# A change to a kernel

A Trainium2 kernel in raw Bass. Each change is traced through the code before it is run; then its result is given, and at the end why.

## The inputs

The reference program's inputs, by name, type and shape:

~~~text
x: float32 [6250, 256]
src: int32 [206250]
dst: int32 [206250]
edge_attr_16: float32 [206250, 16]
edge_attr_4: float32 [206250, 4]
edge_weight: float32 [206250]
L0_gnn_W_self: float32 [256, 256]
L0_gnn_W_neighbor: float32 [256, 256]
L0_gnn_bias: float32 [256]
L1_gnn_W_up0: float32 [64, 64]
L1_gnn_W_up1: float32 [64, 64]
L1_gnn_M1: float32 [16, 64]
L1_gnn_M2: float32 [64, 64]
L1_gnn_M3: float32 [64, 64]
L1_gnn_M4: float32 [64, 256]
L1_gnn_W_lin0: float32 [64, 64]
L1_gnn_W_lin1: float32 [64, 64]
L1_gnn_Wsc0: float32 [64, 64]
L1_gnn_Wsc1: float32 [64, 64]
L1_gnn_Wc0: float32 [64, 5]
L1_gnn_Wc1: float32 [64, 4]
L1_gnn_WB0: float32 [64, 64]
L1_gnn_WB1: float32 [64, 64]
L1_gnn_gamma0: float32 [64]
L1_gnn_beta0: float32 [64]
L1_gnn_gamma1: float32 [64]
~~~

## The kernel

This version passes the check below. Parts that the changes do not touch are left out, as marked.

~~~python
from contextlib import ExitStack
import concourse.bass as bass
from concourse import mybir
F32 = mybir.dt.float32
I32 = mybir.dt.int32
ALU = mybir.AluOpType
ACT = mybir.ActivationFunctionType
AX_X = mybir.AxisListType.X
ds = bass.ds
P = 128
N = 6250
E = 206250
D = 256
C = 64
R = 16
EPS = 1e-5
G = 4
# ... lines 18 to 26 left out
T = 50
NPAD = T * P
LAST = N - (T - 2) * P
NCH = 5
TC = T // NCH
H = T // 2
HN = H * P
NT = T - 1
BN = 320
assert T == NCH * TC and TC % 2 == 0 and 0 < LAST < P and NT < ROUNDS - 1
assert NU % 2 == 0 and SROWS * 4 == NSC and SC // 2 < ETAIL < SC
def bc(ap, axis, n):
    ap = ap.unsqueeze(axis)
    shape = list(ap.shape)
    shape[axis] = n
    return ap.to_broadcast(shape)
def build(nc, x, src, dst, attr16, attr4, weight, w_self, w_nb, bias, w_up0, w_up1, m1, m2, m3, m4,
# ... lines 44 to 46 left out
    x2_tab = nc.dram_tensor("x2_tab", [NPAD, D], F32).ap()
# ... lines 48 to 70 left out
    def rows(tab, t, n):
        return tab[ds(t * P, n * P), :].rearrange("(t p) d -> p t d", p=P)
    with ExitStack() as ctx:
        def sb(name, shape, dt=F32):
            return ctx.enter_context(nc.sbuf_tensor(name, shape, dt))
        def sem(name):
            return ctx.enter_context(nc.semaphore(name))
        acc = sb("acc", [P, 4, NPAD])
# ... lines 79 to 81 left out
        ones = sb("ones", [P, P])
# ... lines 83 to 95 left out
        gb_sb = sb("gb_sb", [P, 3, C])
# ... lines 97 to 105 left out
        eps_sb = sb("eps_sb", [P, 1])
        small = sb("small", [P, 32])
        ps = ctx.enter_context(nc.psum_tensor("ps", [P, 8, 512], F32))
        X = acc[:, 2:4, :].rearrange("p q n -> p (q n)").rearrange("p (t d) -> p t d", d=D)
# ... lines 110 to 167 left out
        with nc.Block() as block:
            @block.sync
            def _(sp):
# ... lines 171 to 189 left out
                for c in range(NCH):
                    sp.wait_ge(s_h, (c + 1) * TC)
                    sp.dma_start(rows(h_tab, c * TC, TC), h_st[:, c * TC:(c + 1) * TC, :]).then_inc(s_hst, 16)
                    if c == 0:
                        sp.wait_ge(s_fill, 16 * 5)
                        for tab, of in tails:
                            if len(tab.shape) == 1:
                                sp.dma_start(tab[0:ETAIL].unsqueeze(0), of[E0:E].unsqueeze(0)).then_inc(s_tail, 16)
                            else:
                                sp.dma_start(tab[0:ETAIL, :], of[E0:E, :]).then_inc(s_tail, 16)
                sp.wait_ge(s_hst, 16 * NCH)
                sp.wait_ge(s_tail, 16 * 5)
            @block.gpsimd
            def _(pool):
                nc.gpsimd.iota(win_i, pattern=[[1, WU]], base=0, channel_multiplier=0).then_inc(s_id, 1)
                nc.gpsimd.memset(ident[:, :], 0.0).then_inc(s_id, 1)
                nc.gpsimd.memset(ones[:, :], 1.0).then_inc(s_id, 1)
                pool.wait_ge(s_id, 3)
                nc.gpsimd.affine_select(out=ident[:, :], in_=ident[:, :], compare_op=ALU.not_equal, fill=1.0, base=0,
                                        pattern=[[-1, P]], channel_multiplier=1).then_inc(s_id, 1)
                nc.gpsimd.tensor_copy(win[:, :], win_i).then_inc(s_id, 1)
                zeroed = (m4_sb, up_sb, sc_sb, lin_sb, wb_sb)
                for tile in zeroed:
                    nc.gpsimd.memset(tile[:], 0.0).then_inc(s_id, 1)
                pool.wait_ge(s_id, 5 + len(zeroed))
                for to, of in wts2:
                    pool.dma_start(to, of).then_inc(s_wts2, 16)
                nc.gpsimd.memset(acc[:, 0:2, :], 0.0).then_inc(s_acc0, 1)
                pool.wait_ge(s_wts2, 16 * len(wts2))
            @block.scalar
            def _(act):
                act.wait_ge(s_zw, 1)
                for tab, of in tails:
                    flat = tab if len(tab.shape) == 1 else tab.rearrange("e f -> (e f)")
                    n = 1 if len(tab.shape) == 1 else tab.shape[1]
                    fill = neg if tab is dst_tail else cst[:, 0:8].bitcast(I32) if tab is src_tail else cst[:, 0:8 * n]
                    act.dma_start(flat.rearrange("(p f) -> p f", p=P), fill).then_inc(s_fill, 16)
                for to, of in wts:
                    act.dma_start(to, of).then_inc(s_wts, 16)
                for c in range(NCH):
                    t0 = c * TC
                    act.wait_ge(s_ln, c + 1)
                    nc.scalar.activation(rstd[:, t0:t0 + TC], lnt[:, 5, :], ACT.Sqrt, bias=eps_sb[:, 0:1],
                                         scale=1.0 / D).then_inc(s_sq, 1)
                    act.wait_ge(s_nb, c + 1)
                    with act.Fori(0, 2) as i:
                        for m in range(TC // 2):
                            t = i * (TC // 2) + (t0 + m)
                            nc.scalar.activation(row(h_st[:, ds(t, 1), :]), row(X[:, ds(t, 1), :]), ACT.Relu,
                                                 bias=nbias[:, ds(t, 1)], scale=rstd[:, ds(t, 1)]).then_inc(s_h, 1)
                act.wait_ge(s_wts, 16 * len(wts))
            @block.vector
            def _(dve):
                count = [0]
                def step(ins):
                    count[0] += 1
                    ins.then_inc(s_v0, 1)
                    dve.wait_ge(s_v0, count[0])
# ... lines 248 to 254 left out
                for c in range(NCH):
                    t0 = c * TC
                    dve.wait_ge(s_xin[c], 16 * (1 + (c == NCH - 1 and c * TC < T - 2)))
                    with dve.Fori(0, 2) as i:
                        for m in range(TC // 2):
                            t = i * (TC // 2) + (t0 + m)
                            nc.vector.bn_stats(row(mv[:, ds(t, 1), :]), row(X[:, ds(t, 1), :])).then_inc(s_bn, 1)
                    dve.wait_ge(s_bn, t0 + TC)
# ... lines 263 to 272 left out
                nc.vector.tensor_reduce(high, chk_i, AX_X, ALU.max).then_inc(s_v0, 1)
                nc.vector.tensor_reduce(low, chk_i, AX_X, ALU.min).then_inc(s_v0, 1)
                count[0] += 3
                dve.wait_ge(s_v0, count[0])
# ... lines 277 to 286 left out
                nc.vector.tensor_tensor(high_u, high_u, low_u, ALU.add).then_inc(s_v0, 1)
                count[0] += 1
                step(nc.vector.tensor_tensor(bad, bad, low, ALU.add))
                nc.vector.tensor_reduce(small[0:SROWS, 21:22], bad, AX_X, ALU.add).then_inc(s_v0, 1)
                count[0] += 1
                step(nc.vector.tensor_reduce(small[0:SROWS, 20:21], high_u, AX_X, ALU.add))
                nc.vector.tensor_tensor(small[0:SROWS, 20:21], small[0:SROWS, 20:21], small[0:SROWS, 21:22], ALU.add).then_inc(s_chk, 1)
# ... lines 294 to 298 left out
                nc.vector.tensor_scalar(small[:, 24:26], small[:, 22:24], -1.0, 1.0, ALU.mult, ALU.add).then_inc(s_v0, 1)
# ... lines 300 to 305 left out
            def _(pe):
                pe.wait_ge(s_id, 5)
                pe.wait_ge(s_first, 1)
                nc.tensor.matmul(ps[:, 5, 0:NSC], ones[0:1, :], base_f[0:1, :], start=True, stop=True).then_inc(s_bps, 1)
                pe.wait_ge(s_chk, 1)
                nc.tensor.matmul(ps[:, 4, 0:2], ones[0:SROWS, :], small[0:SROWS, 20:22], start=True, stop=True).then_inc(s_cnt, 1)
# ... lines 312 to 329 left out
        def edge_syms(ph):
            return dict(
                idx=[sem(f"idx{ph}_{s}") for s in range(2)],
                edge=[sem(f"edge{ph}_{s}") for s in range(2)],
                rad=[sem(f"rad{ph}_{s}") for s in range(2)],
                rad_used=[sem(f"rad_used{ph}_{s}") for s in range(2)],
                got=[[sem(f"got{ph}_{s}{j}") for j in range(2)] for s in range(2)],
                rel=sem(f"rel{ph}"), eq=sem(f"eq{ph}"),
                hot=[sem(f"hot{ph}_{s}") for s in range(2)],
                summed=[[sem(f"summed{ph}_{s}{j}") for j in range(2)] for s in range(2)],
                added=[sem(f"added{ph}_{j}") for j in range(2)],
                base=sem(f"base{ph}"),
# ... lines 342 to 346 left out
        def load_units(sp, layer, S, edge_views, rad_of, rad_to, edge_used, load_tile=None):
# ... lines 348 to 400 left out
        def hot_steps(dve, S, u, use, s, layer):
            def step_rel():
                dve.wait_ge(S["edge"][s], use * 32 + 32)
                base = (bc(base_f[:, ds(u * 2, 1)], 2, G).to_broadcast([P, 2, G]), bc(base_f[:, ds(u * 2, 2)], 2, G))[layer]
                nc.vector.tensor_tensor(rel.rearrange("p (j g) -> p j g", j=2), dsti[:, s, :].rearrange("p (j g) -> p j g", j=2),
                                        base, ALU.subtract).then_inc(S["rel"], 1)
            def step_eq(gu):
# ... lines 408 to 411 left out
                nc.vector.tensor_tensor(to, bc(win[:, 0:w], 1, 8), bc(rel, 2, w), ALU.is_equal).then_inc(S["eq"], 1)
            def step_hot(gu):
                dve.wait_ge(S["eq"], gu + 1)
                if layer == 0:
                    dve.wait_ge(S["summed"][s][1], use)
                    nc.vector.tensor_tensor(hot_u[:, s, :, :], eq_u, bc(wgt[:, s, :], 2, WU), ALU.mult).then_inc(S["hot"][s], 1)
# ... lines 418 to 424 left out
        def set_base(dve, S, layer, pz):
            w = float((WU, W)[layer])
            nc.vector.tensor_scalar(base_f[:, :], base_f[:, :], w, None, ALU.add).then_inc(S["base"], 1)
            nc.vector.tensor_scalar(base_i[:, :], base_i[:, :], w, None, ALU.add).then_inc(S["base"], 1)
            dve.wait_ge(S["base"], pz * 2 + 4)
        def first_base(dve, S, layer):
            nc.vector.tensor_scalar(base_f[:, :], base0_f[:, :], small[:, 24 + layer:25 + layer], None, ALU.mult).then_inc(S["base"], 1)
            dve.wait_ge(S["base"], 1)
            nc.vector.tensor_copy(base_i[:, :], base_f[0:1, :]).then_inc(S["base"], 1)
            dve.wait_ge(S["base"], 2)
# ... lines 435 to 444 left out
        with nc.Block() as block:
            @block.sync
            def _(sp):
                def load_tile(k, pz):
                    sp.wait_ge(tile_x1, pz * NT + k)
                    if isinstance(k, int):
                        sp.dma_start(xt_in[0:LAST, :], x[k * P:N, :]).then_inc(tile_in, 16)
                    else:
                        sp.dma_start(xt_in, x[ds(k * P, P), :]).then_inc(tile_in, 16)
                    sp.dma_start(ht_in, h_tab[ds(k * P, P), :]).then_inc(tile_in, 16)
                load_units(sp, 0, S, ((dsti, dst_u), (wgt, w_u)), lambda u: unit_of(a16_u, u),
                           lambda s: attr[:, s, :].rearrange("p (j n) -> p j n", j=2), [S["hot"]], load_tile)
            @block.gpsimd
            def _(pool):
                gather_units(pool, 0, S, h_tab, S["summed"], 2)
            @block.vector
            def _(dve):
                first_base(dve, S, 0)
                with dve.Fori(0, passes(dve, 0)) as pz:
# ... lines 464 to 466 left out
                    def unit(k, s, last=False, tile=False):
# ... lines 468 to 475 left out
                        nc.vector.tensor_tensor(to, to, ps[:, 6 + s, 0:2 * WU].rearrange("p (h w) -> p h w", h=2),
                                                ALU.add).then_inc(S["added"][s], 1)
                        if tile:
                            done = pz * NT + k
                            if s == 0:
                                dve.wait_ge(tile_tp, done + 1)
                                dve.wait_ge(tile_self, done)
                                nc.vector.tensor_copy(hT, ps[:, 4, 0:D]).then_inc(tile_ht, 1)
                            else:
                                dve.wait_ge(tile_self, done + 1)
                                nc.vector.tensor_tensor(row(X[:, ds(k, 1), :]), xt_in, ps[:, 5, 0:D], ALU.add).then_inc(tile_x1, 1)
# ... lines 487 to 503 left out
            def _(pe):
# ... lines 505 to 519 left out
                def tile_part(k, s):
                    done = pz * NT + k
                    if s == 0:
                        pe.wait_ge(tile_in, done * 32 + 32)
                        pe.wait_ge(tile_ht, done)
# ... lines 525 to 527 left out
                    else:
                        pe.wait_ge(tile_ht, done + 1)
                        pe.wait_ge(tile_x1, done)
                        nc.tensor.matmul(ps[:, 5, 0:D], ones[0:1, :], bias_sb[:, :], start=True, stop=False)
                        for b in range(2):
                            mm = nc.tensor.matmul(ps[:, 5, 0:D], hT[:, b * P:(b + 1) * P], ws_sb[:, b, :], start=False, stop=(b == 1))
# ... lines 534 to 565 left out
            @block.scalar
            def _(act):
                with act.Fori(0, passes(act, 0)) as pz:
                    with act.Fori(0, ROUNDS) as k:
                        for s in range(2):
                            use = pz * ROUNDS + k
                            gu = pz * NU + k * 2 + s
                            act.wait_ge(z1_ready, gu + 1)
                            act.wait_ge(z2_ready, gu)
                            nc.scalar.activation(r1, ps[:, 1, :], ACT.Silu).then_inc(r1_ready, 1)
                            act.wait_ge(z2_ready, gu + 1)
                            act.wait_ge(z3_ready, gu)
                            nc.scalar.activation(r2, ps[:, 2, :], ACT.Silu).then_inc(r2_ready, 1)
                            act.wait_ge(z3_ready, gu + 1)
                            act.wait_ge(r3_stored[s], use * 16)
                            nc.scalar.activation(r3[:, s, :], ps[:, 3, :], ACT.Silu).then_inc(r3_ready, 1)
                            act.wait_ge(r3_ready, gu + 1)
                            act.dma_start(r3_tab[ds(k * 2 + s, 1), :, :].rearrange("o p n -> (o p) n"), r3[:, s, :]).then_inc(r3_stored[s], 16)
                    for s in range(2):
                        act.wait_ge(r3_stored[s], pz * (16 * ROUNDS) + 16 * ROUNDS)
        t_clr = sem("t_clr")
        t_agg = sem("t_agg")
        t_x2 = sem("t_x2")
        t_bn, t_v, t_ln, t_sq, t_nb = (sem(n) for n in ("t_bn", "t_v", "t_ln", "t_sq", "t_nb"))
        t_h = sem("t_h")
        t_tp = sem("t_tp")
        t_ht = sem("t_ht")
# ... lines 593 to 599 stand in the diff
        def flat(ap):
            return ap.rearrange("p t d -> p (t d)")
        with nc.Block() as block:
            def store(sp, c):
                sp.wait_ge(t_ht, (c + 1) * PC)
                sp.dma_start(h2t_tab[:, c * TC * D:(c + 1) * TC * D],
                             h2t[:, c % 2].rearrange("p t d -> p (t d)")).then_inc(t_st[0][c % 2], 16)
                sp.wait_ge(t_up, (c + 1) * PC)
                sp.dma_start(rows(up_tab, c * TC, TC), ups[:, c % 2]).then_inc(t_st[1][c % 2], 16)
            @block.sync
# ... lines 610 to 623 stand in the diff
                    for n in range(PC):
                        pair = c * PC + n
                        if pair >= 2:
                            pe.wait_ge(t_x2, pair - 1)
                        for half in range(2):
                            for k in range(2):
                                mm = nc.tensor.matmul(ps[:, pair % 2, half * D:(half + 1) * D],
                                                      acc[:, k, ds((pair * 2 + half) * P, P)], wn_sb[:, k, :],
                                                      start=(k == 0), stop=(k == 1))
                        mm.then_inc(t_agg, 1)
                neighbors(0)
                for c in range(NCH):
                    if c + 1 < NCH:
                        neighbors(c + 1)
                    for n in range(PC + 1):
                        if n < PC:
                            pair = c * PC + n
                            pe.wait_ge(t_h, pair * 4 + 4)
# ... lines 642 to 657 left out
            @block.vector
            def _(dve):
                count = [0]
                def step(ins):
                    count[0] += 1
                    ins.then_inc(t_v, 1)
                    dve.wait_ge(t_v, count[0])
                nc.vector.memset(X[:, T - 1, :], 0.0).then_inc(t_clr, 1)
                nc.vector.memset(small[:, 0:1], 0.0).then_inc(t_clr, 1)
                dve.wait_ge(t_clr, 2)
                nc.vector.memset(small[0:LAST, 0:1], 1.0).then_inc(t_clr, 1)
                dve.wait_ge(t_clr, 3)
                nc.vector.tensor_scalar(X[:, T - 2, :], X[:, T - 2, :], small[:, 0:1], None, ALU.mult).then_inc(t_clr, 1)
                nc.vector.tensor_scalar(m4_sb[:, :, 2, :], m4_sb[:, :, 2, :], 3.0 ** -0.5, None, ALU.mult).then_inc(t_clr, 1)
                dve.wait_ge(t_clr, 5)
                def x2_of(c):
                    for n in range(PC + 1):
                        if n < PC:
                            pair = c * PC + n
                            dve.wait_ge(t_agg, pair + 1)
                            xt = flat(X[:, 2 * pair:2 * pair + 2, :])
                            nc.vector.tensor_tensor(xt, xt, ps[:, pair % 2, :], ALU.add).then_inc(t_x2, 1)
                        if n >= 1:
                            pair = c * PC + n - 1
                            dve.wait_ge(t_x2, pair + 1)
                            for t in (2 * pair, 2 * pair + 1):
                                nc.vector.bn_stats(mv[:, t, :], X[:, t, :]).then_inc(t_bn, 1)
                    dve.wait_ge(t_bn, (c + 1) * TC)
                    if c >= 1:
                        dve.wait_ge(t_nb, c)
                    ln_stats(c, step, t_ln)
# ... lines 689 to 695 left out
                for c in range(NCH + 1):
                    if c < NCH:
                        x2_of(c)
                        dve.wait_ge(t_sq, c + 1)
                        ln_scale(c, step, t_nb)
                    if c >= 1:
                        ups_of(c - 1)
            @block.scalar
            def _(act):
                def deviation(c):
                    act.wait_ge(t_ln, c + 1)
                    nc.scalar.activation(rstd[:, c * TC:(c + 1) * TC], lnt[:, 5, :], ACT.Sqrt, bias=eps_sb[:, 0:1],
                                         scale=1.0 / D).then_inc(t_sq, 1)
                deviation(0)
                for c in range(NCH):
                    t0 = c * TC
                    act.wait_ge(t_nb, c + 1)
                    if c >= 2:
                        act.wait_ge(t_tp, (c - 1) * PC)
                    for i in range(TC):
                        xt, ht = X[:, t0 + i, :], h2p[:, c % 2, i, :]
                        how = dict(bias=nbias[:, t0 + i:t0 + i + 1], scale=rstd[:, t0 + i:t0 + i + 1])
                        nc.scalar.activation(ht[:, 0:C], xt[:, 0:C], ACT.Relu, **how).then_inc(t_h, 1)
                        nc.scalar.activation(ht[:, C:D].rearrange("p (v c) -> p c v", v=3),
                                             xt[:, C:D].rearrange("p (c v) -> p c v", v=3), ACT.Relu, **how).then_inc(t_h, 1)
                    if c + 1 < NCH:
                        deviation(c + 1)
                    if c >= 2:
                        act.wait_ge(t_st[0][c % 2], 16 * (c // 2))
                        act.wait_ge(t_up_ps, (c - 1) * PC)
                    for n in range(PC):
                        pair = c * PC + n
# ... lines 728 to 734 stand in the diff
        scaled = [[sem(f"scaled{s}{j}") for j in range(2)] for s in range(2)]
        y_part = sem("y_part")
        y_ready = [sem(f"y_ready{j}") for j in range(2)]
        add_below = sem("add_below")
        with nc.Block() as block:
            @block.sync
            def _(sp):
                load_units(sp, 1, S3, ((dsti, dst_u), (sh, a4_u)),
                           lambda u: r3_tab[ds(u, 1), :, :].rearrange("o p n -> (o p) n"), lambda s: r3[:, s, :],
                           [S3["hot"], [scaled[s][1] for s in range(2)]])
            @block.gpsimd
            def _(pool):
                gather_units(pool, 1, S3, up_tab, prods, 3)
            @block.scalar
            def _(act):
                with act.Fori(0, passes(act, 1)) as pz:
                    act.wait_ge(S3["fresh"], pz)
                    with act.Fori(0, ROUNDS) as k:
                        for s in range(2):
                            for j in range(2):
                                use, gu = pz * ROUNDS + k, pz * NU + k * 2 + s
                                if j == 0:
                                    act.wait_ge(S3["edge"][s], use * 32 + 32)
                                act.wait_ge(S3["got"][s][j], k * (16 * G) + 16 * G)
                                act.wait_ge(y_ready[j], gu)
                                for g in range(G):
                                    q = j * G + g
                                    for v in range(3):
                                        a = 4 * q + v + 1
                                        last = nc.scalar.activation(x1s[:, j, v, g, :], rows_g[:, s, q, (v + 1) * C:(v + 2) * C],
                                                                    ACT.Copy, scale=sh[:, s, a:a + 1])
                                last.then_inc(scaled[s][j], 1)
                    act.sem_inc(S3["settled"], 1)
            @block.tensor
            def _(pe):
                def radial(s, j, use):
# ... lines 771 to 773 left out
                    for g in range(G):
                        n = 2 * j + g // 2
                        mm = nc.tensor.matmul(ps[:, 2 * j + g // 2, (g % 2) * D:(g % 2 + 1) * D], r3[:, s, n * P:(n + 1) * P],
# ... lines 777 to 792 left out
                with pe.Fori(0, passes(pe, 1)) as pz:
# ... lines 794 to 801 left out
                    for s in range(2):
                        for j in range(2):
                            use, gu = pz * ROUNDS + (ROUNDS - 1), pz * NU + (NU - 2 + s)
                            if (s, j) != (1, 1):
                                s1, j1 = (s, 1) if j == 0 else (1 - s, 0)
                                radial(s1, j1, use + (s if j else 0))
# ... lines 808 to 816 stand in the diff
                        t = ps[:, 2 * j:2 * j + 2, :].rearrange("p a (g b c) -> p (a g) b c", g=2, b=4)
                        up = rows_g[:, s, j * G:(j + 1) * G, :].rearrange("p g (b c) -> p g b c", b=4)
                        to = prod[:, j, :, :, :]
                        dve.wait_ge(scaled[s][j], use + 1)
                        dve.wait_ge(prods[(s + 1 - j) % 2][1 - j], use + (s if j == 0 else 1))
                        nc.vector.tensor_tensor(y, x1s[:, j, 0], x1s[:, j, 1], ALU.add).then_inc(y_part, 1)
# ... lines 823 to 825 left out
                        nc.vector.tensor_tensor(to[:, :, 0:6:5, :], t[:, :, 0:2, :], bc(up[:, :, 0, :], 2, 2), ALU.mult)
                        dve.wait_ge(y_part, gu * 2 + (j + 1))
                        nc.vector.tensor_tensor(y, y, x1s[:, j, 2], ALU.add).then_inc(y_ready[j], 1)
                        nc.vector.tensor_tensor(to[:, :, 1:4, :], bc(t[:, :, 3, :], 2, 3), up[:, :, 1:4, :], ALU.mult)
                        dve.wait_ge(y_ready[j], gu + 1)
                        nc.vector.tensor_tensor(to[:, :, 4, :], t[:, :, 2, :], y, ALU.mult).then_inc(prods[s][j], 1)
                    def add_window(u, use, gu, s, j):
                        b = dve.value_load(base_i[0:1, ds(u * 2 + j, 1)], min_val=0, max_val=N - 1)
# ... lines 834 to 836 left out
                        below, m0, both = acc[C:P, 0:3, ds(b, W)], acc[0:C, 1, ds(b, W)], acc[:, 0:3:2, ds(b, W)]
                        nc.vector.tensor_tensor(below, below, sums[C:P, 0:3, :], ALU.add).then_inc(add_below, 1)
                        nc.vector.tensor_tensor(m0, m0, sums[0:C, 3, :], ALU.add)
                        dve.wait_ge(add_below, gu * 2 + (j + 1))
                        nc.vector.tensor_tensor(both, both, sums[:, 4:6, :], ALU.add).then_inc(S3["added"][j], 1)
# ... lines 842 to 870 left out
        X2 = work[:, 0:T * D].rearrange("p (t d) -> p t d", d=D)
        spare = work[:, T * D:]
        el = [mlp, spare]
        a0 = [e[:, 0:BN] for e in el]
        sq = [e[:, BN:4 * BN].rearrange("p (v n) -> p v n", v=3) for e in el]
        hu = [e[:, 4 * BN:5 * BN] for e in el]
        hw = [e[:, 5 * BN:6 * BN] for e in el]
        hp = [e[:, 6 * BN:7 * BN] for e in el]
        h2s = mlp[:, 0:4 * D].rearrange("p (s h d) -> p s h d", s=2, h=2)
        osq = spare[:, 0:12 * C].rearrange("p (s h d) -> p s h d", s=2, h=2)
        tot = mlp[:, 4 * D:4 * D + 8 * C].rearrange("p (h d) -> p h d", h=2)
        par = mlp[:, 1536:1536 + 2 * C].rearrange("p (a c) -> p a c", a=2)
        mean = mlp[:, 1664:1664 + C]
        stat = mlp[:, 1728:1728 + 2 * C].rearrange("p (a c) -> p a c", a=2)
        scl = mlp[:, 1856:1856 + D].rearrange("p (q c) -> p q c", q=4)
        O = acc[:, :, HN:].rearrange("p q (t h c) -> p q t h c", t=H, h=2)
        O0 = acc[:, 0, HN:].rearrange("p (n c) -> p n c", c=C)
        xsq = acc[:, 1, 0:HN]
        NB = HN // BN
        TH = H // NCH
        u_x2 = sem("u_x2")
# ... lines 892 to 898 stand in the diff
        u_ad = [sem(f"u_ad{s}") for s in range(2)]
        u_z = sem("u_z")
        u_v = sem("u_v")
        u_par = sem("u_par")
        u_mean = sem("u_mean")
        u_xc = sem("u_xc")
        u_xsq = sem("u_xsq")
        u_var = sem("u_var")
# ... lines 907 to 912 stand in the diff
            @block.sync
            def _(sp):
                sp.dma_start(X2, rows(x2_tab, 0, T)).then_inc(u_x2, 16)
# ... lines 916 to 922 stand in the diff
                load(H - 1, H // 2, 0)
# ... lines 924 to 929 stand in the diff
                        if m > 0:
                            stores += 1
                            sp.dma_start(out[t * P:(t + m) * P, :].rearrange("(t p) d -> p t d", p=P), X2[:, t:t + m, :]).then_inc(u_out, 16)
                sp.dma_start(out[(T - 2) * P:N, :], X2[0:LAST, T - 2, :]).then_inc(u_out, 16)
                sp.wait_ge(u_out, 16 * stores)
            @block.gpsimd
            def _(pool):
                pool.wait_ge(u_x2, 16)
                nc.gpsimd.tensor_tensor(X2[:, :, 0:C], X2[:, :, 0:C], bc(gb_sb[:, 1, :], 1, T), ALU.add).then_inc(u_beta, 1)
            @block.tensor
            def _(pe):
# ... lines 941 to 954 stand in the diff
                    for q in range(4):
                        nc.tensor.matmul(o[:, :, q * C:(q + 1) * C], acc[:, q, ds(i * P, P)], wb_sb[:, min(q, 1), :],
                                         start=(q == 0), stop=False)
                    pe.wait_ge(u_h2[s], k * 16 + 16)
                    for h in range(2):
                        for b in range(2):
                            mm = nc.tensor.matmul(o[:, h, b * P:(b + 1) * P], h2s[:, s, h, b * P:(b + 1) * P], sc_sb[:, b, :],
                                                  start=False, stop=(h == 1 and b == 1))
                    mm.then_inc(u_o[s], 1)
                for k in range(H // 2):
                    for s in range(2):
                        pair(k * 2 + s, k, s)
                pair(H - 1, H // 2, 0)
# ... lines 968 to 987 stand in the diff
                    act.wait_ge(u_ad[s], k * 2)
                    nc.scalar.activation(osq[:, s, :, :], ps[:, s, :].rearrange("p (h d) -> p h d", h=2)[:, :, C:D],
                                         ACT.Square).then_inc(u_cp[s], 1)
                    nc.scalar.activation(O[:, :, ds(i, 1), :, :].rearrange("p q o h c -> p (q o) h c"), o, ACT.Copy).then_inc(u_cp[s], 1)
                with act.Fori(0, H // 2) as k:
# ... lines 993 to 1030 stand in the diff
                    dve.wait_ge(u_cp[s], k * 2 + 2)
                    dve.wait_ge(u_ad[1 - s], k * 2 + 2 * s)
                    nc.vector.tensor_tensor(tot[:, :, 0:C], tot[:, :, 0:C],
                                            O[:, 0, ds(i, 1), :, :].rearrange("p o h c -> p (o h) c"), ALU.add).then_inc(u_ad[s], 1)
                    nc.vector.tensor_tensor(tot[:, :, C:D], tot[:, :, C:D], osq[:, s, :, :], ALU.add).then_inc(u_ad[s], 1)
                with dve.Fori(0, H // 2) as k:
                    for s in range(2):
                        pair(k * 2 + s, k, s)
                pair(H - 1, H // 2, 0)
                dve.wait_ge(u_ad[0], 2 * (H // 2) + 2)
                dve.wait_ge(u_cp[0], 2 * (H // 2) + 2)
                dve.wait_ge(u_cp[1], 2 * (H // 2))
                count = [0]
                def step(ins):
                    count[0] += 1
                    ins.then_inc(u_v, 1)
# ... lines 1047 to 1080 stand in the diff
        ("w_lin0", "L1_gnn_W_lin0"), ("w_lin1", "L1_gnn_W_lin1"), ("w_sc0", "L1_gnn_Wsc0"), ("w_sc1", "L1_gnn_Wsc1"),
        ("wc0", "L1_gnn_Wc0"), ("wc1", "L1_gnn_Wc1"), ("w_b0", "L1_gnn_WB0"), ("w_b1", "L1_gnn_WB1"),
        ("gamma0", "L1_gnn_gamma0"), ("beta0", "L1_gnn_beta0"), ("gamma1", "L1_gnn_gamma1"))
def kernel(**inputs):
# ... lines 1085 to 1093 left out
    args["out"] = nc.dram_tensor("out_0", (N, D), F32, kind="ExternalOutput").ap()
# ... lines 1095 to 1097 left out
~~~

## The check

Each version is built for the chip and then run in the instruction-level simulator with its race detector on. The run must end, and the outputs must be finite and agree with the reference within bounds. A version can fail by a data race, a semaphore race, a deadlock, NaN or inf, wrong values, a read of memory that it has not written, or a refusal by the build. The simulator fills memory that was never written with NaN and refuses most reads of bytes that still belong to an earlier tile.

## Change 1, to the kernel above

~~~diff
--- before.py
+++ after.py
@@ -593,7 +593,9 @@
         t_up_ps = sem("t_up_ps")
         t_up = sem("t_up")
         t_st = [[sem(f"t_st{i}{s}") for s in range(2)] for i in range(2)]
-        t_x2st = sem("t_x2st")
+        t_x2st = [sem(f"t_x2st{i}") for i in range(2)]
+        CH = -(-(T // 2) // TC)
+        s_clear = sem("s_clear")
         stage = work[:, :].rearrange("p (a s t d) -> p a s t d", a=3, s=2, t=TC)
         h2p, h2t, ups = stage[:, 0], stage[:, 1], stage[:, 2]
         PC = TC // 2
@@ -610,14 +612,23 @@
             def _(sp):
                 for c in range(NCH):
                     sp.wait_ge(t_x2, (c + 1) * PC)
-                    sp.dma_start(rows(x2_tab, c * TC, TC), X[:, c * TC:(c + 1) * TC, :]).then_inc(t_x2st, 16)
+                    sp.dma_start(rows(x2_tab, c * TC, TC), X[:, c * TC:(c + 1) * TC, :]).then_inc(t_x2st[c >= CH], 16)
                     if c >= 1:
                         store(sp, c - 1)
                 store(sp, NCH - 1)
-                sp.wait_ge(t_x2st, 16 * NCH)
+                sp.wait_ge(t_x2st[0], 16 * CH)
+                sp.wait_ge(t_x2st[1], 16 * (NCH - CH))
                 for i in range(2):
                     for s in range(2):
                         sp.wait_ge(t_st[i][s], 16 * ((NCH + 1 - s) // 2))
+            @block.gpsimd
+            def _(pool):
+                pool.wait_ge(t_nb, CH)
+                pool.wait_ge(t_h, 2 * TC * CH)
+                pool.wait_ge(t_x2st[0], 16 * CH)
+                nc.gpsimd.memset(acc[:, 2, :], 0.0).then_inc(s_clear, 1)
+                pool.wait_ge(t_agg, T // 2)
+                nc.gpsimd.memset(acc[:, 0:2, :], 0.0).then_inc(s_clear, 1)
             @block.tensor
             def _(pe):
                 def neighbors(c):
@@ -728,7 +739,6 @@
                         act.wait_ge(t_tp, pair + 1)
                         nc.scalar.activation(flat(h2t[:, c % 2, 2 * n:2 * n + 2, :]), ps[:, 2 + pair % 2, :], ACT.Copy).then_inc(t_ht, 1)
         S3 = edge_syms(3)
-        s_clear = sem("s_clear")
         t_ready = [[sem(f"t_ready{s}{j}") for j in range(2)] for s in range(2)]
         S3["rad_used"] = [t_ready[s][1] for s in range(2)]
         prods = [[sem(f"prods{s}{j}") for j in range(2)] for s in range(2)]
@@ -808,9 +818,7 @@
                             sums(s, j, use, gu)
             @block.vector
             def _(dve):
-                nc.vector.memset(acc[:, 0:3, :], 0.0).then_inc(s_clear, 1)
                 first_base(dve, S3, 1)
-                dve.wait_ge(s_clear, 1)
                 with dve.Fori(0, passes(dve, 1)) as pz:
                     dve.wait_ge(S3["fresh"], pz)
                     def products(s, j, k, use, gu):
@@ -892,7 +900,7 @@
         u_beta = sem("u_beta")
         u_lin = [sem(f"u_lin{s}") for s in range(2)]
         u_in = [sem(f"u_in{s}") for s in range(2)]
-        u_el = sem("u_el")
+        u_el = [sem(f"u_el{s}") for s in range(2)]
         u_h2 = [sem(f"u_h2{s}") for s in range(2)]
         u_o = [sem(f"u_o{s}") for s in range(2)]
         u_cp = [sem(f"u_cp{s}") for s in range(2)]
@@ -907,6 +915,7 @@
         u_st = sem("u_st")
         u_rt = sem("u_rt")
         u_fin = sem("u_fin")
+        u_fin1 = sem("u_fin1")
         u_out = sem("u_out")
         h2v = h2t_tab.rearrange("p (h t d) -> p h t d", h=2, d=D)
         with nc.Block() as block:
@@ -916,7 +925,8 @@
                 def load(i, k, s):
                     sp.wait_ge(u_o[s], k)
                     sp.dma_start(h2s[:, s, :, :], h2v[:, :, ds(i, 1), :].rearrange("p h o d -> p (h o) d")).then_inc(u_h2[s], 16)
-                sp.wait_ge(u_el, 9 * NB)
+                for s in range(2):
+                    sp.wait_ge(u_el[s], 9 * NB // 2)
                 with sp.Fori(0, H // 2) as k:
                     for s in range(2):
                         load(k * 2 + s, k, s)
@@ -924,6 +934,7 @@
                 stores = 1
                 for n in range(NCH):
                     for h in range(2):
+                        sp.wait_ge(u_fin1, 2 * n + h + 1)
                         sp.wait_ge(u_fin, 2 * n + h + 1)
                         t = h * H + n * TH
                         m = min(TH, T - 2 - t)
@@ -941,14 +952,15 @@
                 with pe.Fori(0, NB // 2) as k:
                     for s in range(2):
                         n = (k * 2 + s) * BN
-                        pe.wait_ge(u_el, k * 18)
+                        pe.wait_ge(u_el[s], k * 9)
                         for q, parts in enumerate((((0, 0), (1, 0)), ((0, 1),), ((1, 1), (2, 2)), ((2, 1),))):
                             for h in range(2):
                                 for b, wl in parts:
                                     mm = nc.tensor.matmul(ps[:, 4 * s + q, 0:BN], lin_sb[:, wl, h, :], acc[:, b, ds(n + h * HN, BN)],
                                                           start=(h == 0 and (b, wl) == parts[0]), stop=(h == 1 and (b, wl) == parts[-1]))
                         mm.then_inc(u_lin[s], 1)
-                pe.wait_ge(u_el, 9 * NB)
+                for s in range(2):
+                    pe.wait_ge(u_el[s], 9 * NB // 2)
                 def pair(i, k, s):
                     o = ps[:, s, :].rearrange("p (h d) -> p h d", h=2)
                     pe.wait_ge(u_cp[s], k * 2)
@@ -968,20 +980,23 @@
                 pe.wait_ge(u_par, 1)
                 nc.tensor.matmul(ps[:, 4, 0:C], ones[:, :], par[:, 0, :], start=True, stop=True).then_inc(u_mean, 1)
                 pe.wait_ge(u_par, 2)
-                nc.tensor.matmul(ps[:, 5, 0:2 * C], ones[:, :], par.rearrange("p a c -> p (a c)"), start=True, stop=True).then_inc(u_var, 1)
+                nc.tensor.matmul(ps[:, 5, 0:C], ones[:, :], par[:, 1, :], start=True, stop=True).then_inc(u_var, 1)
+                pe.wait_ge(u_par, 3)
+                nc.tensor.matmul(ps[:, 6, 0:C], ones[:, :], par[:, 0, :], start=True, stop=True).then_inc(u_var, 1)
             @block.scalar
             def _(act):
                 with act.Fori(0, NB // 2) as k:
                     for s in range(2):
                         act.wait_ge(u_lin[s], k + 1)
-                        act.wait_ge(u_el, k * 18)
+                        act.wait_ge(u_el[s], k * 9)
                         b = 4 * s
                         for to, col in ((hu[s], (3, 1)), (hp[s], (7, 6)), (hw[s], (4, 2))):
                             nc.scalar.activation(to, ps[:, b, 0:BN], ACT.Identity, scale=wc_sb[:, col[0]:col[0] + 1],
                                                  bias=wc_sb[:, col[1]:col[1] + 1]).then_inc(u_in[s], 1)
                         nc.scalar.activation(a0[s], ps[:, b, 0:BN], ACT.Copy).then_inc(u_in[s], 1)
                         nc.scalar.activation(sq[s], ps[:, b + 1:b + 4, 0:BN], ACT.Square).then_inc(u_in[s], 1)
-                act.wait_ge(u_el, 9 * NB)
+                for s in range(2):
+                    act.wait_ge(u_el[s], 9 * NB // 2)
                 def pair(i, k, s):
                     o = ps[:, s, :].rearrange("p (h q c) -> p q h c", h=2, q=4)
                     act.wait_ge(u_o[s], k + 1)
@@ -993,38 +1008,41 @@
                     for s in range(2):
                         pair(k * 2 + s, k, s)
                 pair(H - 1, H // 2, 0)
+                act.wait_ge(u_st, 1)
+                nc.scalar.activation(stat[:, 1, :], stat[:, 1, :], ACT.Sqrt, bias=eps_sb[:, 0:1]).then_inc(u_rt, 1)
                 act.wait_ge(u_xc, 1)
                 nc.scalar.activation(xsq, acc[:, 0, HN:], ACT.Square).then_inc(u_xsq, 1)
-                act.wait_ge(u_st, 1)
-                nc.scalar.activation(stat, stat, ACT.Sqrt, bias=eps_sb[:, 0:1]).then_inc(u_rt, 1)
+                act.wait_ge(u_st, 2)
+                nc.scalar.activation(stat[:, 0, :], stat[:, 0, :], ACT.Sqrt, bias=eps_sb[:, 0:1]).then_inc(u_rt, 1)
             @block.vector
             def _(dve):
                 with dve.Fori(0, NB // 2) as k:
                     for s in range(2):
-                        b, base = 4 * s, k * 18 + 9 * s
+                        b = 4 * s
                         L = ds((k * 2 + s) * BN, BN)
                         def after(m):
-                            dve.wait_ge(u_el, base + m)
+                            dve.wait_ge(u_el[s], k * 9 + m)
                         dve.wait_ge(u_in[s], k * 5 + 5)
                         vv, gq = sq[s][:, 0, :], sq[s][:, 1, :]
-                        nc.vector.tensor_tensor(vv, vv, sq[s][:, 1, :], ALU.add).then_inc(u_el, 1)
-                        nc.vector.tensor_tensor(hu[s], hu[s], a0[s], ALU.mult).then_inc(u_el, 1)
-                        nc.vector.tensor_tensor(hp[s], hp[s], a0[s], ALU.mult).then_inc(u_el, 1)
+                        nc.vector.tensor_tensor(vv, vv, sq[s][:, 1, :], ALU.add).then_inc(u_el[s], 1)
+                        nc.vector.tensor_tensor(hu[s], hu[s], a0[s], ALU.mult).then_inc(u_el[s], 1)
+                        nc.vector.tensor_tensor(hp[s], hp[s], a0[s], ALU.mult).then_inc(u_el[s], 1)
                         after(1)
-                        nc.vector.tensor_tensor(vv, vv, sq[s][:, 2, :], ALU.add).then_inc(u_el, 1)
+                        nc.vector.tensor_tensor(vv, vv, sq[s][:, 2, :], ALU.add).then_inc(u_el[s], 1)
                         after(2)
                         nc.vector.scalar_tensor_tensor(out=hu[s], in0=hu[s], scalar=wc_sb[:, 0:1], in1=a0[s],
-                                                       op0=ALU.add, op1=ALU.mult).then_inc(u_el, 1)
+                                                       op0=ALU.add, op1=ALU.mult).then_inc(u_el[s], 1)
                         after(4)
-                        nc.vector.tensor_tensor(hw[s], hw[s], vv, ALU.mult).then_inc(u_el, 1)
+                        nc.vector.tensor_tensor(hw[s], hw[s], vv, ALU.mult).then_inc(u_el[s], 1)
                         nc.vector.scalar_tensor_tensor(out=gq, in0=vv, scalar=wc_sb[:, 8:9], in1=hp[s],
-                                                       op0=ALU.mult, op1=ALU.add).then_inc(u_el, 1)
+                                                       op0=ALU.mult, op1=ALU.add).then_inc(u_el[s], 1)
                         after(6)
-                        nc.vector.tensor_tensor(acc[:, 0, L], hu[s], hw[s], ALU.add).then_inc(u_el, 1)
+                        nc.vector.tensor_tensor(acc[:, 0, L], hu[s], hw[s], ALU.add).then_inc(u_el[s], 1)
                         after(7)
                         nc.vector.scalar_tensor_tensor(out=acc[:, 1:4, L], in0=bc(gq, 1, 3), scalar=wc_sb[:, 5:6],
-                                                       in1=ps[:, b + 1:b + 4, 0:BN], op0=ALU.add, op1=ALU.mult).then_inc(u_el, 1)
-                dve.wait_ge(u_el, 9 * NB)
+                                                       in1=ps[:, b + 1:b + 4, 0:BN], op0=ALU.add, op1=ALU.mult).then_inc(u_el[s], 1)
+                for s in range(2):
+                    dve.wait_ge(u_el[s], 9 * NB // 2)
                 nc.vector.memset(tot[:, :, :], 0.0).then_inc(u_z, 1)
                 dve.wait_ge(u_z, 1)
                 def pair(i, k, s):
@@ -1047,34 +1065,53 @@
                     dve.wait_ge(u_v, count[0])
                 nc.vector.tensor_tensor(par[:, 0, :], tot[:, 0, 0:C], tot[:, 1, 0:C], ALU.add).then_inc(u_par, 1)
                 step(nc.vector.tensor_tensor(tot[:, 0, C:D], tot[:, 0, C:D], tot[:, 1, C:D], ALU.add))
-                step(nc.vector.tensor_reduce(par[:, 1, :], tot[:, 0, C:D].rearrange("p (v c) -> p c v", v=3), AX_X, ALU.add))
+                nc.vector.tensor_reduce(par[:, 1, :], tot[:, 0, C:D].rearrange("p (v c) -> p c v", v=3), AX_X, ALU.add).then_inc(u_par, 1)
+                dve.wait_ge(u_par, 2)
                 dve.wait_ge(u_mean, 1)
-                step(nc.vector.tensor_scalar(mean, ps[:, 4, 0:C], 1.0 / N, None, ALU.mult))
+                nc.vector.tensor_scalar(mean, ps[:, 4, 0:C], 1.0 / N, None, ALU.mult).then_inc(u_v, 1)
+                count[0] += 1
+                dve.wait_ge(u_var, 1)
+                nc.vector.tensor_scalar(stat[:, 1, :], ps[:, 5, 0:C], 1.0 / (3 * N), None, ALU.mult).then_inc(u_st, 1)
+                dve.wait_ge(u_v, count[0])
                 step(nc.vector.tensor_tensor(O0, O0, bc(mean, 1, T), ALU.subtract))
                 step(nc.vector.memset(O[:, 0, H - 1, 1, :], 0.0))
-                step(nc.vector.memset(small[:, 0:1], 0.0))
-                step(nc.vector.memset(small[0:LAST, 0:1], 1.0))
                 nc.vector.tensor_scalar(O[:, 0, H - 2, 1, :], O[:, 0, H - 2, 1, :], small[:, 0:1], None, ALU.mult).then_inc(u_xc, 1)
+                dve.wait_ge(u_rt, 1)
+                step(nc.vector.reciprocal(stat[:, 1, :], stat[:, 1, :]))
+                step(nc.vector.tensor_tensor(scl[:, 1, :], stat[:, 1, :], gb_sb[:, 2, :], ALU.mult))
+                groups = [(n, h) for n in range(NCH) for h in range(2)]
+                def parts(n, h, q):
+                    o = O[:, q:q + 1 + 2 * q, TH * n:TH * n + TH, h, :]
+                    xt = X2[:, h * H + TH * n:h * H + TH * n + TH, :]
+                    if q == 0:
+                        return o, xt[:, :, 0:C].unsqueeze(1)
+                    return o, xt[:, :, C:D].rearrange("p t (c v) -> p v t c", v=3)
+                def add_part(some, q, done):
+                    for m in range(len(some) + 1):
+                        if m < len(some):
+                            o, _ = parts(*some[m], q)
+                            nc.vector.tensor_tensor(o, o, bc(bc(scl[:, q, :], 1, TH), 1, 1 + 2 * q), ALU.mult).then_inc(u_v, 1)
+                            count[0] += 1
+                        if m >= 1:
+                            o, xt = parts(*some[m - 1], q)
+                            dve.wait_ge(u_v, count[0] - (m < len(some)))
+                            nc.vector.tensor_tensor(xt, xt, o, ALU.add).then_inc(done, 1)
+                dve.wait_ge(u_x2, 16)
+                dve.wait_ge(u_beta, 1)
+                add_part(groups[0:2], 1, u_fin1)
                 dve.wait_ge(u_xsq, 1)
                 nc.vector.tensor_reduce(par[:, 0, :], xsq.rearrange("p (n c) -> p c n", c=C), AX_X, ALU.add).then_inc(u_par, 1)
-                dve.wait_ge(u_var, 1)
-                step(nc.vector.tensor_scalar(stat[:, 0, :], ps[:, 5, 0:C], 1.0 / N, None, ALU.mult))
-                nc.vector.tensor_scalar(stat[:, 1, :], ps[:, 5, C:2 * C], 1.0 / (3 * N), None, ALU.mult).then_inc(u_st, 1)
-                dve.wait_ge(u_rt, 1)
-                step(nc.vector.reciprocal(stat, stat))
+                add_part(groups[2:3], 1, u_fin1)
+                dve.wait_ge(u_var, 2)
+                nc.vector.tensor_scalar(stat[:, 0, :], ps[:, 6, 0:C], 1.0 / N, None, ALU.mult).then_inc(u_st, 1)
+                add_part(groups[3:4], 1, u_fin1)
+                dve.wait_ge(u_rt, 2)
+                step(nc.vector.reciprocal(stat[:, 0, :], stat[:, 0, :]))
                 step(nc.vector.tensor_tensor(scl[:, 0, :], stat[:, 0, :], gb_sb[:, 0, :], ALU.mult))
-                step(nc.vector.tensor_tensor(scl[:, 1, :], stat[:, 1, :], gb_sb[:, 2, :], ALU.mult))
-                step(nc.vector.tensor_copy(scl[:, 2:4, :], bc(scl[:, 1, :], 1, 2)))
-                dve.wait_ge(u_beta, 1)
-                for n in range(NCH):
-                    for h in range(2):
-                        o = O[:, :, TH * n:TH * n + TH, h, :]
-                        xt = X2[:, h * H + TH * n:h * H + TH * n + TH, :]
-                        step(nc.vector.tensor_tensor(o, o, bc(scl, 2, TH), ALU.mult))
-                        nc.vector.tensor_tensor(xt[:, :, 0:C], xt[:, :, 0:C], o[:, 0, :, :], ALU.add).then_inc(u_v, 1)
-                        count[0] += 1
-                        xv = xt[:, :, C:D].rearrange("p t (c v) -> p v t c", v=3)
-                        nc.vector.tensor_tensor(xv, xv, o[:, 1:4, :, :], ALU.add).then_inc(u_fin, 1)
+                add_part(groups[0:4], 0, u_fin)
+                for group in groups[4:]:
+                    add_part([group], 1, u_fin1)
+                    add_part([group], 0, u_fin)
 _INS = (("x", "x"), ("src", "src"), ("dst", "dst"), ("attr16", "edge_attr_16"), ("attr4", "edge_attr_4"), ("weight", "edge_weight"),
         ("w_self", "L0_gnn_W_self"), ("w_nb", "L0_gnn_W_neighbor"), ("bias", "L0_gnn_bias"), ("w_up0", "L1_gnn_W_up0"),
         ("w_up1", "L1_gnn_W_up1"), ("m1", "L1_gnn_M1"), ("m2", "L1_gnn_M2"), ("m3", "L1_gnn_M3"), ("m4", "L1_gnn_M4"),
~~~

### Trace

1. Hunks in order.
- Block 3 names: `t_x2st` becomes a pair of semaphores; `CH`; `s_clear` is created earlier.
- Block 3 sync: stores of `X` increment `t_x2st[c >= CH]`, with two closing waits.
- Block 3 gets a gpsimd body: memset of `acc[:, 2, :]`, then of `acc[:, 0:2, :]`.
- Block 4 vector: loses its memset of `acc[:, 0:3, :]` and the wait on `s_clear`.
- Last block: `u_el` splits by `s` on sync, PE, ACT and DVE; `u_fin1` is new.
- Variance: two matmuls, in banks 5 and 6; ACT takes two Sqrt steps; the `small` memsets go; DVE scales and adds through `add_part`.

2. Early clear, plane 2. `X` views `acc[:, 2:4, :]` as 50 tiles of 256. Plane 2 has 6400 elements, so tiles 0 to 24. `CH = -(-25 // 10)` = 3, so chunks 0 to 2 cover tiles 0 to 29. Who touches tiles 0 to 24?
- DVE adds: the stores wait for `t_x2 >= (c + 1) * PC`, and the pool waits for those stores.
- DVE `bn_stats`: `dve.wait_ge(t_bn, (c + 1) * TC)` stands before `ln_scale(c, step, t_nb)`, so `t_nb >= 3` follows 30 stats.
- ACT Relu: two increments per tile, and `2 * TC * CH` = 60 is exactly the end of chunk 2.
- Store DMAs: three of 16 on `t_x2st[0]`, awaited at 48, the full total. The Trainium skill's DMA page warns that partial counts of shared semaphores do not tell which bytes landed; 48 is not partial.

Chunks 3 and 4 start at tile 30, in plane 3. No printed access to plane 2 is left unordered.

3. Early clear, planes 0 and 1. `neighbors` reads `acc[:, k, ...]` for k = 0, 1, and its last matmul per pair does `mm.then_inc(t_agg, 1)`. There are 5 * 5 = 25 pairs and the wait is `T // 2` = 25. The TensorE page says matmuls finish in program order, so the last increment covers all reads. Two memsets on disjoint planes need no order between them.

4. Removed wait in block 4. Is the clear finished before `add_window`? The memsets are in the preceding Block, and no printed wait reads `s_clear` now. The order therefore comes from the Block boundary. Printed blocks close with waits for DMAs (`sp.wait_ge(t_x2st...)`, `act.wait_ge(s_wts...)`), which fits a boundary that joins the engines' own work. The Trainium skill does not say what the boundary does, so some doubt remains here. `first_base` writes only `base_f` and `base_i`. The same three planes are cleared as before.

5. Closing waits of block 3: `t_x2st[0]` reaches 16*3 and `t_x2st[1]` reaches 16*2, from five stores. Consistent.

6. `u_el` by halves. NB = 3200/320 = 10; k runs 0 to 4, nine increments per trip and half, total 45 = `9 * NB // 2`.
- PE, k = 0: waits for 0; banks 4s to 4s+3. At k = 1, s = 0 it waits for `u_el[0] >= 9`, all nine ops of the former trip, including op 9, which reads banks 1 to 3. Half 1 uses banks 4 to 7, so not waiting for it is harmless.
- PE reads columns `n` and `n + HN` of its own block. DVE writes `acc[:, :, L]` of a block only after `u_in[s]`, which follows that block's `u_lin[s]`. Other blocks have other columns.
- ACT rewrites `hu[s]`, `sq[s]` and the rest after `k * 9` of the same half; `el` uses `mlp` for 0 and `spare` for 1.
- DVE k = 4, s = 1: `after(7)` waits for 36 + 7 = 43; op 9 makes 45. Op 6 reads op 4's `vv`, op 7 reads op 3's `hp`, op 8 needs 5 and 6: all inside their waits, with in-order completion on one engine.
- sync, PE, ACT and DVE each await both halves before `h2s`, `osq` and `tot` reuse `mlp` and `spare` and the matmuls of `pair` reuse the banks.

7. Statistics. `u_par` comes only from DVE, in order: sum (1), `par[:, 1]` (2), the later `par[:, 0]` (3). Is `par[:, 0]` overwritten while PE reads it? `dve.wait_ge(u_mean, 1)` precedes the overwrite, and the bank 5 matmul now reads only `par[:, 1, :]`. Bank 6 is written after `u_par >= 3`; its last readers were awaited by the `u_el` totals. DVE reads bank 5 after `u_var` 1 and bank 6 after 2.

8. Wait cycle? ACT now takes `u_st` 1, Sqrt, `u_xc`, Square, `u_st` 2, Sqrt. DVE gives `u_st` 1, `u_xc`, waits `u_rt` 1, then `u_xsq`, gives `u_par` 3, waits `u_var` 2, gives `u_st` 2, waits `u_rt` 2. Each wait's supplier has already been released; no cycle. The mean's `u_v` increment is counted, and `dve.wait_ge(u_v, count[0])` stands before `bc(mean, 1, T)` is read. `par[:, 1]` no longer goes through `step`, and its count is dropped too.

9. Mask. `small[:, 0:1]` is now inherited from block 3, where it is zeroed and then set to 1 on partitions 0 to 105 (LAST = 6250 - 6144 = 106). Later printed writes to `small` in between: none. The same value serves tile 48 = H + (H - 2).

10. `add_part`. For two groups: m = 0 multiplies (count c+1); m = 1 multiplies (c+2) and waits c+1, the first multiply, then adds; m = 2 waits c+2 and adds. One group: multiply, wait, add. Shapes: q = 1 gives [P, 3, 5, 64] on both sides; q = 0 gives [P, 1, 5, 64]. Plane slices are 0:1 and 1:4. The broadcast of `scl[:, 1, :]` replaces the former copies. `bc` of a `bc` only adds a zero step.

11. Overlap with the Square. ACT reads `acc[:, 0, HN:]` and writes `acc[:, 1, 0:HN]`. DVE meanwhile scales `O[:, 1:4]`, columns from HN on. Disjoint. Scaling plane 0 comes after `u_xsq`. `X2` is touched after `u_x2` and `u_beta`.

12. Output stores. Both counters advance in group order 2n + h: `u_fin1` over 0-1, 2, 3, 4..., `u_fin` over 0-3, 4.... sync waits both at 2n + h + 1, ending at 10 each, before the last store of tile 48.

13. Three extra semaphores; the full count cannot be formed. The riskiest access is the pool memset of plane 2 under X, closed by `pool.wait_ge(t_x2st[0], 16 * CH)` with the waits on `t_h` and `t_nb`. The unprinted boundary of step 4 is the remaining doubt. No failure was found; the forecast is that the version passes.

Verdict before the run: it passes the check (chance of passing: 87 in 100).

### Result

The version passed the check.

## Why change 1 passed

A near version failed with a semaphore race:

~~~text
SemaphoreRace: SP (I-2426) increments semaphore 183:t_x2st from 48 to 64 and is not ordered after Pool (I-2451)'s wait for it >= 48, which can be met by SP (I-2412) (incremented it to 16), SP (I-2414) (incremented it to 32), SP (I-2420) (incremented it to 48) and also by SP (I-2414) (incremented it to 32), SP (I-2420) (incremented it to 48) and this update: on hardware the wait may pass after either.
~~~

From that version to this one:

~~~diff
--- before.py
+++ after.py
@@ -594,5 +594,6 @@
         t_up = sem("t_up")
         t_st = [[sem(f"t_st{i}{s}") for s in range(2)] for i in range(2)]
-        t_x2st = sem("t_x2st")
+        t_x2st = [sem(f"t_x2st{i}") for i in range(2)]
+        CH = -(-(T // 2) // TC)
         s_clear = sem("s_clear")
         stage = work[:, :].rearrange("p (a s t d) -> p a s t d", a=3, s=2, t=TC)
@@ -612,9 +613,10 @@
                 for c in range(NCH):
                     sp.wait_ge(t_x2, (c + 1) * PC)
-                    sp.dma_start(rows(x2_tab, c * TC, TC), X[:, c * TC:(c + 1) * TC, :]).then_inc(t_x2st, 16)
+                    sp.dma_start(rows(x2_tab, c * TC, TC), X[:, c * TC:(c + 1) * TC, :]).then_inc(t_x2st[c >= CH], 16)
                     if c >= 1:
                         store(sp, c - 1)
                 store(sp, NCH - 1)
-                sp.wait_ge(t_x2st, 16 * NCH)
+                sp.wait_ge(t_x2st[0], 16 * CH)
+                sp.wait_ge(t_x2st[1], 16 * (NCH - CH))
                 for i in range(2):
                     for s in range(2):
@@ -622,8 +624,7 @@
             @block.gpsimd
             def _(pool):
-                half = -(-(T // 2) // TC)
-                pool.wait_ge(t_nb, half)
-                pool.wait_ge(t_h, 2 * TC * half)
-                pool.wait_ge(t_x2st, 16 * half)
+                pool.wait_ge(t_nb, CH)
+                pool.wait_ge(t_h, 2 * TC * CH)
+                pool.wait_ge(t_x2st[0], 16 * CH)
                 nc.gpsimd.memset(acc[:, 2, :], 0.0).then_inc(s_clear, 1)
                 pool.wait_ge(t_agg, T // 2)
@@ -1065,5 +1066,5 @@
                 nc.vector.tensor_tensor(par[:, 0, :], tot[:, 0, 0:C], tot[:, 1, 0:C], ALU.add).then_inc(u_par, 1)
                 step(nc.vector.tensor_tensor(tot[:, 0, C:D], tot[:, 0, C:D], tot[:, 1, C:D], ALU.add))
-                step(nc.vector.tensor_reduce(par[:, 1, :], tot[:, 0, C:D].rearrange("p (v c) -> p c v", v=3), AX_X, ALU.add))
+                nc.vector.tensor_reduce(par[:, 1, :], tot[:, 0, C:D].rearrange("p (v c) -> p c v", v=3), AX_X, ALU.add).then_inc(u_par, 1)
                 dve.wait_ge(u_par, 2)
                 dve.wait_ge(u_mean, 1)
~~~

The riskiest new act is Pool's `memset(acc[:, 2, :], 0.0)`. Plane 2 is `X` tiles 0 to 24, which the stores of chunks 0 to 2 (tiles 0 to 29) still read.

In the near version all five stores incremented one `t_x2st`, and Pool waited for 48. The message names SP (I-2426), taking it from 48 to 64 unordered with Pool (I-2451)'s wait. That is likely the store of chunk 3. Increments of I-2414, I-2420 and this one could meet 48 without I-2412's. The Trainium skill's DMA page gives the mechanism: up to 16 engines finish one DMA independently, so a later DMA's early increments can fill an earlier one's count. Pool could then clear bytes a store was still reading; that outcome was not run.

Here `t_x2st[c >= CH]` with `CH` = 3 sends chunks 0 to 2 to `t_x2st[0]` and chunks 3 and 4 to `t_x2st[1]`. `pool.wait_ge(t_x2st[0], 16 * CH)` waits for 48, everything that semaphore ever gets, so no later increment can meet it. The deciding rule comes from the message, and the DMA page supports it. The original kernel waited only for `16 * NCH` = 80, also a full total.

The last hunk mends a second fault, which the message does not report. In the near version `u_par` got only one increment before `dve.wait_ge(u_par, 2)`, and the next one stands later on the same engine, so by the code that wait could never have been met.

On a chip. No chip run of this version is shown, and a pass in the simulator leaves that open.

The trace in hindsight. The decisive step is 2: it found three DMAs of 16 on `t_x2st[0]`, 48 as the full total, and cited the DMA page's warning about partial counts. That is the line the near run shows to matter.

The counts of 60 Relu increments, 25 pairs, 45 per `u_el` half and 10 per store counter recount correctly.

Step 2 takes the rate of `t_nb` from `ln_scale`, whose body is left out. Step 4 guesses at the Block boundary. The pass settles the latter for the checker only: it accepted the clear without the removed `dve.wait_ge(s_clear, 1)`.

To carry over. When a new wait is placed part-way through a stream of DMAs that share one semaphore, check whether a later DMA can increment it before the wait is met. The wait is sound if its value is the full total of the DMAs counted on that semaphore.
